# A change to a kernel

A Trainium2 kernel in raw Bass. Each change is traced through the code before it is run; then its result is given, and at the end why.

## The inputs

From the reference program:

~~~python
kernel_name = 'mk_cond_seq_d2_seqx_r4_29cc88'
~~~

The reference program's inputs, by name, type and shape:

~~~text
x: float32 [2, 1024, 288]
cond_1152: float32 [2, 288]
L0_cond_P: float32 [288, 64]
L0_cond_W: float32 [2016, 288]
L0_cond_b: float32 [2016]
L1_cond_qkv_w: float32 [288, 864]
L1_cond_qkv_b: float32 [864]
L1_cond_proj_w: float32 [288, 288]
L1_cond_proj_b: float32 [288]
L1_cond_fc1_w: float32 [288, 1152]
L1_cond_fc1_b: float32 [1152]
L1_cond_fc2_w: float32 [1152, 288]
L1_cond_fc2_b: float32 [288]
L1_cond_ada_w: float32 [288, 1728]
L1_cond_ada_b: float32 [1728]
~~~

## The kernel

This version passes the check below. Parts that the changes do not touch are left out, as marked.

~~~python
from contextlib import ExitStack
import concourse.bass as bass
from concourse import mybir
F32 = mybir.dt.float32
F16 = mybir.dt.float16
ALU = mybir.AluOpType
ACT = mybir.ActivationFunctionType
AX = mybir.AxisListType
B, T, D = 2, 1024, 288
R = 64
H, DH = 16, 18
MLP = 4 * D
P = 128
NT = B * T // P
CH = 512
NCH = B * T // CH
TPC = CH // P
# ... lines 18 to 25 stand in the diff
def build(nc, x, c, pmat, wskew, bskew, qkv_w, qkv_b, proj_w, proj_b, fc1_w, fc1_b, fc2_w, fc2_b, ada_w, ada_b, out):
    with ExitStack() as ctx:
        def sb(name, shape, dt=F32):
            return ctx.enter_context(nc.sbuf_tensor(name, shape, dt))
        def sem(name):
            return ctx.enter_context(nc.semaphore(name))
        psum = ctx.enter_context(nc.psum_tensor("psum", [P, 8, 512], F32))
        bank = [psum[:, i, :] for i in range(8)]
        X = sb("X", [P, NT, D])
# ... lines 35 to 54 stand in the diff
        ident = sb("ident", [P, P])
        ones = sb("ones", [P, P])
        scratch = sb("scratch", [P, 9320])
        used = [0]
        def part(rows, *dims):
            n = 1
            for d in dims:
                n *= d
            a = scratch[0:rows, used[0]:used[0] + n]
            used[0] += n
            if len(dims) == 2:
                a = a.rearrange("p (a b) -> p a b", a=dims[0])
            if len(dims) == 3:
# ... lines 68 to 80 stand in the diff
        SC = part(P, 4, 3, B)
        sc = SC[:, 3]
# ... lines 83 to 99 stand in the diff
        T1 = part(P, R)
        NTs = part(P, R)
        ST = sb("ST", [P, 2, 8, NT])
        MV = sb("MV", [P, 2, NT, 2])
        BN = sb("BN", [P, 2, 6])
        FOUR = sb("FOUR", [1, P], F16)
        SELV = sb("SELV", [P, DH], F16)
# ... lines 107 to 112 left out
        XN = scratch[:, o:o + 2 * TPC * DX].rearrange("p (a t n) -> p a t n", a=2, t=TPC)
# ... lines 114 to 116 left out
        HT = scratch[:, o:o + 5 * CH].bitcast(F16).rearrange("p (a s n) -> p a s n", a=2, s=5)
        o += 5 * CH
        QS = scratch[:, o:o + 4 * CH].bitcast(F16).rearrange("p (a s n) -> p a s n", a=4, s=2)
        assert o + 4 * CH <= 9320
        QKT = [big[:, 14336:22528].bitcast(F16).rearrange("p (w c) -> p w c", w=2),
               big[:, 0:8192].bitcast(F16).rearrange("p (w c) -> p w c", w=2)]
        VT = big[:, 8192:12288].bitcast(F16)
        E = big[:, 12288:12288 + 3 * CH].rearrange("p (a n) -> p a n", a=3)
        CST = big[:, 12288 + 3 * CH:14336].bitcast(F16)
        MASKQ, MASKK = CST[0:8, 0:CH], CST[0:9, CH:2 * CH]
        AO = stage[:, 0:NT * D].rearrange("p (b a e c d) -> p b a e c d", b=B, a=8, e=2, c=8)
        GT = [big[:, 0:NF * CH].bitcast(F16).rearrange("p (s f n) -> p s f n", s=2, f=NF),
# ... lines 129 to 149 stand in the diff
        delta_ready, x_rot = sem("delta_ready"), sem("x_rot")
        weights = sem("weights")
        mod_part = sem("mod_part")
        bn_s, stats, root2, scales = sem("bn_s"), sem("stats"), sem("root2"), sem("scales")
        ht_ones = sem("ht_ones")
        xn_ready, tr_ready, t32_ready, cast_done, split_done = (
            sem(n) for n in ("xn_ready", "tr_ready", "t32_ready", "cast_done", "split_done"))
        qk_ready, qk_high, qk_low = sem("qk_ready"), sem("qk_high"), sem("qk_low")
        qk_out = [sem(f"qk_out{i}") for i in range(4)]
        att_const = sem("att_const")
        att_rows = [sem(f"att_rows{i}") for i in range(2)]
        qk_in = [sem(f"qk_in{i}") for i in range(NCH)]
        v_in = [sem(f"v_in{i}") for i in range(NCH)]
        max_in = [sem(f"max_in{i}") for i in range(NCH)]
        mx_ready, mx_used, mx_half = sem("mx_ready"), sem("mx_used"), sem("mx_half")
        s_ready, exp_done = sem("s_ready"), sem("exp_done")
        vg_psum, vg_ready, pv_ready, o_sum, o_norm = (sem(n) for n in ("vg_psum", "vg_ready", "pv_ready", "o_sum", "o_norm"))
        proj_ready, proj_mul, x_mid = sem("proj_ready"), sem("proj_mul"), sem("x_mid")
        fc1_ready, gelu_sb, g_high, g_low = sem("fc1_ready"), sem("gelu_sb"), sem("g_high"), sem("g_low")
        fc2_ready, y_mul, y_ready = sem("fc2_ready"), sem("y_mul"), sem("y_ready")
# ... lines 170 to 194 stand in the diff
        FB = [bank[2], bank[3], bank[4]]
        YB = [bank[5], bank[6]]
        PARTS = ((0, 0, P), (1, 1, P), (2, 0, P), (3, 1, P), (0, 2, P), (1, 3, P), (4, 4, 98))
        MT = [(126 * m, min(126, 3 * D - 126 * m)) for m in range(7)]
# ... lines 199 to 204 left out
        MROWS = HALVES + 8
        LEAD = 22
        BEHIND = 2
        def operand(n, w, u, g, rows):
            r = R * (n % 2)
            return QKT[n // 2][r:r + rows, w, 4 * u + g:4 * u + g + 64 * P - 63:64]
        block = ctx.enter_context(nc.Block())
        @block.sync
        def _(sp):
            for b, (r0, n) in enumerate(BLK):
                sp.dma_start(PS[0:n, b, :], pmat[r0:r0 + n, :]).then_inc(in_p, 16)
# ... lines 216 to 239 stand in the diff
                    sp.wait_ge(qk_low, idx + 1)
                    sp.dma_start(qkd[:, n, f0:f0 + k, :].rearrange("c f n -> f c n"), QS[0:k, idx % 4, :, :]).then_inc(qk_out[idx % 4], 16)
                for j in range(4):
                    sp.wait_ge(qk_out[j], 16 * len(range(j, NQ * (n + 1), 4)))
            def rows_in(dst, r, n, half, w, s_):
                sp.dma_start(dst[r:r + DH, :].rearrange("p (h c) -> p h c", h=H),
                             qkd[half, n, D * w:D * w + D, :].rearrange("(h d) c -> d h c", h=H)).then_inc(s_, 16)
# ... lines 247 to 253 left out
            def const_rows(n):
                r = R * (n % 2) + HALVES
                for w, k, src in ((0, 8, MASKQ), (1, 9, MASKK)):
                    sp.dma_start(QKT[n // 2][r:r + k, w, :].rearrange("p (h c) -> p h c", h=H),
                                 src.unsqueeze(1).broadcast_to([k, H, CH])).then_inc(att_rows[n // 2], 16)
            def max_row(n):
                sp.wait_ge(mx_half, n + 1)
                r = R * (n % 2) + MROWS
                sp.dma_start(QKT[n // 2][r:r + 1, 0, :].rearrange("p (j u) -> p j u", j=P), MR[:, n, :]).then_inc(max_in[n], 16)
            sp.wait_ge(att_const, 1)
            sp.wait_ge(fill_done, NFILL)
            const_rows(0)
# ... lines 266 to 276 stand in the diff
            qk_rows(2)
            halves_out(3)
            qk_rows(3)
            max_row(0)
            sp.wait_ge(vg_psum, 4)
            v_rows(2)
            max_row(1)
            sp.wait_ge(vg_psum, 8)
            v_rows(3)
            max_row(2)
            max_row(3)
            for t in range(NT):
                sp.wait_ge(y_ready, t + 1)
# ... lines 290 to 296 stand in the diff
            def chain(ins):
                steps[0] += 1
                ins.then_inc(pool_step, 1)
                pool.wait_ge(pool_step, steps[0])
            pool.memset(CT[:, :, :], 0.0).then_inc(ct_clear, 1)
            chain(pool.memset(ident[:, :], 0.0))
            chain(pool.memset(below[:, :], -1.0))
            chain(pool.affine_select(out=ident[:, :], in_=ident[:, :], compare_op=ALU.not_equal, fill=1.0, base=0,
# ... lines 305 to 322 stand in the diff
            chain(pool.memset(lowrow[64:P, :], -1.0))
            chain(pool.affine_select(out=lowrow[96:P, :], in_=lowrow[96:P, :], compare_op=ALU.not_equal, fill=0.0, base=0,
                                     pattern=[[0, 1]], channel_multiplier=1))
            chain(pool.tensor_copy(SELV[:, :], ident[:, 0:DH]))
            for j in (DH, R, R + DH):
# ... lines 328 to 339 stand in the diff
                r = slice(0, 98)
                chain(pool.tensor_scalar(src[r, 2, :], src[r, 2, :], FINE, None, ALU.mult))
# ... lines 342 to 354 stand in the diff
                sel = pool.affine_select(out=dst.rearrange("p (m c) -> p m c", m=8), in_=dst.rearrange("p (m c) -> p m c", m=8),
                                         compare_op=keep, fill=0.0, base=0, pattern=[[-1, 8], [0, 64]], channel_multiplier=1)
                chain(sel) if dst is MASKQ else sel.then_inc(att_const, 1)
        @block.tensor
        def _(pe):
            pe.wait_ge(consts, 1)
            pe.wait_ge(in_p, 48)
# ... lines 362 to 453 stand in the diff
                    pe.wait_ge(g_new, k + 1)
                    if k >= 2:
# ... lines 456 to 477 stand in the diff
            mm.then_inc(rot_psum, 1)
# ... lines 479 to 491 stand in the diff
                if t >= 2:
                    pe.wait_ge(x_rot, t - 1)
                pe.matmul(FILL[t % 2][:, 0:D], ZT[:, P * t:P * t + P], ROT[:, t // 8, :], start=True, stop=True).then_inc(delta_ready, 1)
            def turn(n):
                pe.wait_ge(xn_ready, n + 1)
                for b, (r0, k) in enumerate(BLK):
# ... lines 498 to 500 left out
                    for j in range(TPC):
                        rows = 96 if b == 2 else P
                        mm = pe.transpose(f[0:rows, P * j:P * j + P], XN[:, n % 2, j, r0:r0 + rows], ident[:, :])
                    mm.then_inc(tr_ready, 1)
            def qkv(n):
# ... lines 506 to 508 left out
                for m, (f0, k) in enumerate(MT):
# ... lines 510 to 512 left out
                    for p_, (a_, w_, r) in enumerate(PARTS):
                        mm = pe.matmul(QB[idx % 2][0:k, :], WQ[0:r, w_, f0:f0 + k], HT[0:r, n % 2, a_, :], start=(p_ == 0), stop=(p_ == 6))
# ... lines 515 to 520 left out
            def maxima(s_):
# ... lines 522 to 527 left out
                for g in range(4):
                    mm = pe.matmul(MXB[s_ % 2][:, P * g:P * g + P], operand(n, 0, u, g, MROWS), operand(n, 1, u, g, MROWS),
# ... lines 530 to 577 left out
            def project(n):
# ... lines 579 to 581 left out
                for j in range(TPC):
# ... lines 583 to 585 left out
                    for p_, (a_, w_, r) in enumerate(PARTS):
                        mm = pe.matmul(QB[t % 2][:, 0:D], HT[0:r, n % 2, a_, P * j:P * j + P], WP[0:r, w_, :], start=(p_ == 0), stop=(p_ == 6))
# ... lines 588 to 593 left out
            def fc1(n):
# ... lines 595 to 597 left out
                for m in range(NF):
# ... lines 599 to 601 left out
                    for p_, (a_, w_, r) in enumerate(PARTS):
                        mm = pe.matmul(FB[idx % 3], W1[0:r, w_, P * m:P * m + P], HT[0:r, n % 2, a_, :], start=(p_ == 0), stop=(p_ == 6))
                    mm.then_inc(fc1_ready, 1)
            def fc2(n):
# ... lines 606 to 610 left out
                for j in range(TPC):
# ... lines 612 to 614 left out
                    cols = slice(P * j, P * j + P)
                    for half in range(2):
                        pe.matmul(YB[t % 2][:, 0:D], FOUR[:, :], B2[:, half, :], start=(half == 0), stop=False)
                    for f in range(NF):
                        for a_, w_ in ((0, 0), (1, 0), (0, 1)):
                            mm = pe.matmul(YB[t % 2][:, 0:D], g[:, a_, f, cols], W2[:, w_, f, :], start=False, stop=(f == NF - 1 and w_ == 1))
# ... lines 621 to 627 left out
                    fc2(n - 1)
            fc2(3 * NCH - 1)
        @block.scalar
# ... lines 631 to 691 stand in the diff
            def turn_out(n, l):
                for b in range(3):
                    idx = 3 * n + b
# ... lines 695 to 697 left out
                    rows = 96 if b == 2 else P
                    batch = (n % NCH) // 2
                    src, dst = TRB[idx % 2][0:rows, :], T32[0:rows, idx % 2, :]
                    if l == 0:
                        src = src.rearrange("p (a m v) -> p a m v", a=TPC, m=8)
                        dst = dst.rearrange("p (m a v) -> p a m v", a=TPC, m=8)
                    if l is None:
                        cp = act.mul(dst, src, FINE)
                    else:
                        cp = act.activation(dst, src, ACT.Identity,
                                            scale=MOD[0:rows, 2 * l + 1, b, batch:batch + 1], bias=MOD[0:rows, 2 * l, b, batch:batch + 1])
# ... lines 709 to 755 left out
        def _(dve):
            dve.wait_ge(gram, 1)
            dve.wait_ge(consts, 1)
            dve.tensor_copy(G[:, 0:R], MISC[0:R, 0:R]).then_inc(g_new, 1)
            dve.tensor_copy(A[:, :], PS[0:R, 0, :]).then_inc(a_new, 1)
            dve.wait_ge(g_new, 1)
            dve.wait_ge(a_new, 1)
            def silu_cond():
                dve.wait_ge(silu_e, 1)
                dve.tensor_scalar(SC[:, 1], SC[:, 0], 1.0, None, ALU.add).then_inc(silu_e, 1)
                dve.wait_ge(silu_e, 2)
# ... lines 767 to 819 stand in the diff
            def stat(l, t):
                idx = NT * l + t
                if t >= 2 or l:
                    dve.wait_ge(bn_s, 2 * idx - 2)
                dve.bn_stats(BN[:, t % 2, :], X[:, t, :]).then_inc(bn_s, 1)
# ... lines 825 to 987 left out
def kernel(**inputs):
# ... lines 989 to 994 left out
    for name in _INS:
        a = _np.ascontiguousarray(inputs[name])
        arrays[f"in_{name}_dram"] = a
        args.append(nc.dram_tensor(f"in_{name}_dram", a.shape, _mybir.dt.from_np(a.dtype), kind="ExternalInput").ap())
    args.append(nc.dram_tensor("out_0_dram", (2, 1024, 288), _mybir.dt.float32, kind="ExternalOutput").ap())
# ... lines 1000 to 1002 left out
~~~

## The check

Each version is built for the chip and then run in the instruction-level simulator with its race detector on. The run must end, and the outputs must be finite and agree with the reference within bounds. A version can fail by a data race, a semaphore race, a deadlock, NaN or inf, wrong values, a read of memory that it has not written, or a refusal by the build. The simulator fills memory that was never written with NaN and refuses most reads of bytes that still belong to an earlier tile. The race detector takes semaphore waits and drains, with what follows from them, as order. Queue order serves between TensorE's matmuls and transposes, except in the row-tile case below; on another engine it does not order a compute instruction's write after an earlier compute instruction's read, whatever the distance. It also counts as data races, when nothing orders them, two engines on one PSUM bank and 32-partition quadrant, reads included; two matmuls from different row tiles of one tiling mode into one bank and quadrant; and two Pool instructions in which different Q7 cores both read or both write the same 16 partitions, the cores being counted from each operand's start partition. A wait on an engine's compute instruction covers its earlier compute instructions. Most reads of SBUF or PSUM bytes last written under another tensor's name are refused, padding included.

## Change 1, to the kernel above

~~~diff
--- before.py
+++ after.py
@@ -18,8 +18,8 @@
 BLK = ((0, 128), (128, 128), (256, 32))
 NF = MLP // P
 NSKEW = R * (R - 1) // 2
-WROWS = 126
-WTILES = NSKEW // WROWS
+WTILES = 16
+WROWS = NSKEW // WTILES
 SQUARINGS = 16
 FINE = 64.0
 EPS = 1e-6
@@ -35,20 +35,24 @@
         big = sb("big", [P, 22528])
         WL = big[0:WROWS, 0:WTILES * D].rearrange("p (t n) -> p t n", t=WTILES)
         o = WTILES * D
-        WT = big[:, o:o + 3 * (NSKEW + 1)].rearrange("p (b n) -> p b n", b=3)
-        o += 3 * (NSKEW + 1)
         ADA = big[:, o:o + 18 * D].rearrange("p (b n) -> p b n", b=3)
+        o += 18 * D
+        SWP = big[:, o:o + 3 * D].rearrange("p (b n) -> p b n", b=3)
+        o += 3 * D
+        SW1 = big[:, o:o + 12 * D].rearrange("p (b n) -> p b n", b=3)
+        o += 12 * D
+        SCB = big[0:WROWS, o:o + 6 * D].rearrange("p (s b n) -> p s b n", s=3, b=B)
+        assert o + 6 * D <= 22528 - 3 * B * T
         XT = big[:, 22528 - 3 * B * T:22528].rearrange("p (b t) -> p b t", b=3)
         stage = sb("stage", [P, 18 * D])
         SWQ = stage[:, 0:9 * D].rearrange("p (b n) -> p b n", b=3)
         SW2 = stage[:, 9 * D:18 * D].rearrange("p (b n) -> p b n", b=NF)
-        SWP = big[:, 0:3 * D].rearrange("p (b n) -> p b n", b=3)
-        SW1 = big[:, 3 * D:15 * D].rearrange("p (b n) -> p b n", b=3)
+        CB = stage[0:WROWS, 9 * D:11 * D].rearrange("p (b n) -> p b n", b=B)
+        JUNK = stage[0:WROWS, 11 * D:15 * D].rearrange("p (a n) -> p a n", a=4)
         WQ = sb("WQ", [P, 5, 3 * D], F16)
         WP = sb("WP", [P, 5, D], F16)
         W1 = sb("W1", [P, 5, MLP], F16)
         W2 = sb("W2", [P, 2, NF, D], F16)
-        SB2 = big[0:1, 15 * D:16 * D]
         B2 = sb("B2", [1, 2, D], F16)
         GATE = sb("GATE", [P, 2, B, D])
         MOD = sb("MOD", [P, 4, 3, B])
@@ -68,13 +72,15 @@
                 a = a.rearrange("p (a b c) -> p a b c", a=dims[0], b=dims[1])
             return a
         ZT = part(R, B * T)
-        ROW = part(1, NSKEW + 1)
+        SB2 = part(1, D)
+        VR = part(WROWS, 2, B, WTILES)
+        BR = part(WROWS, WTILES)
         ADAB = part(1, 6 * D)
         ROT = part(R, B, D)
         below = part(R, R)
         lowrow = sb("lowrow", [P, 1])
         TWO = part(P, P)
-        MI = part(P, 3, P)
+        II = part(P, P)
         PS = part(P, 3, R)
         PT2 = part(P, D)
         CT = part(P, 3, B)
@@ -83,17 +89,16 @@
         G = part(R, 2 * R)
         A = part(R, R)
         RI = part(R, R)
-        HALF = part(R, R)
+        SG = part(R, R)
         RHO = part(R, R)
         ROWS = part(R, 4, R)
         CG = part(R, R)
         CA = part(R, R)
         RA = part(R, R)
-        TR = part(R, 2, R)
+        DJ = part(R, 2, R)
         dg = part(R, 8)
         V2 = part(P, R)
-        LT = part(R, B, R)
-        LM = part(R, B, R)
+        UP = part(R, B, R)
         NEGI = part(R, R)
         XX = part(P, 2 * R)
         YY = part(P, 2, 2 * R)
@@ -129,21 +134,25 @@
               big[:, NF * CH:2 * NF * CH].bitcast(F16).rearrange("p (s f n) -> p s f n", s=2, f=NF)]
         G32 = big[:, 2 * NF * CH:2 * NF * CH + 2 * CH].rearrange("p (a n) -> p a n", a=2)
         YT = big[:, 2 * (NF + 1) * CH:2 * (NF + 1) * CH + 6 * D].rearrange("p (a n) -> p a n", a=6)
+        vd = nc.dram_tensor("skew_entries", [B, NSKEW], F32, kind="Internal").ap()
         qkd = nc.dram_tensor("qkv_halves", [2, NCH, 3 * D, CH], F16, kind="Internal").ap()
-        in_p, in_c, in_w, in_row, in_ada, in_adab, in_wt = (sem(n) for n in ("in_p", "in_c", "in_w", "in_row", "in_ada", "in_adab", "in_wt"))
+        in_p, in_c, in_cb, in_w, in_br, in_ada, in_adab = (sem(n) for n in ("in_p", "in_c", "in_cb", "in_w", "in_br", "in_ada", "in_adab"))
+        in_wq, in_wp, in_w1, in_w2 = (sem(n) for n in ("in_wq", "in_wp", "in_w1", "in_w2"))
         in_x = [sem(f"in_x{i}") for i in range(NCH)]
         consts = sem("consts")
         pool_step = sem("pool_step")
         ct_clear = sem("ct_clear")
         silu_e = sem("silu_e")
         silu = sem("silu")
+        cb_e, cb_done = sem("cb_e"), sem("cb_done")
+        v_sum, v_all, v_out_done, up_clear, up_in = sem("v_sum"), sem("v_all"), sem("v_out_done"), sem("up_clear"), sem("up_in")
         gram = sem("gram")
         state0 = sem("state0")
         piv_row, piv_inv, gcoef, g_new = sem("piv_row"), sem("piv_inv"), sem("gcoef"), sem("g_new")
         rho_ready, row_ready = sem("rho_ready"), sem("row_ready")
-        a_row, a_sum, a_piv, acoef, a_new, a_sign = sem("a_row"), sem("a_sum"), sem("a_piv"), sem("acoef"), sem("a_new"), sem("a_sign")
+        a_row, a_piv, acoef, a_new, a_sign = sem("a_row"), sem("a_piv"), sem("acoef"), sem("a_new"), sem("a_sign")
         fill_ready, fill_done = sem("fill_ready"), sem("fill_done")
-        skew_raw, skew_sb, skew_low, skew_psum, skew_ready = sem("skew_raw"), sem("skew_sb"), sem("skew_low"), sem("skew_psum"), sem("skew_ready")
+        skew_psum, skew_ready = sem("skew_psum"), sem("skew_ready")
         exp_psum, exp_sb = sem("exp_psum"), sem("exp_sb")
         diag, root, basis = sem("diag"), sem("root"), sem("basis")
         rot_psum, rot_sb = sem("rot_psum"), sem("rot_sb")
@@ -170,25 +179,26 @@
         y_out = [sem(f"y_out{i}") for i in range(6)]
         xn_main = sem("xn_main")
         PIV = [bank[0], bank[1]]
-        AROW = bank[2]
+        AROW = [bank[2], bank[5]]
         FILL = [bank[3], bank[4]]
-        SKEW = bank[5]
         EXPM = bank[6]
         MISC = bank[7]
-        FPT, FW, FX, FZ, FG, FM = 0, 1, 13, 25, 29, 33
-        NFILL = 34
-        fill_step = {1: [0]}
-        for n in range(12):
-            fill_step.setdefault(2 + n, []).append(FW + n)
-            fill_step.setdefault(20 + n, []).append(FX + n)
-        for n in range(4):
-            fill_step.setdefault(36 + 4 * n, []).append(FZ + n)
-            fill_step.setdefault(53 + 2 * n, []).append(FG + n)
-        fill_step.setdefault(61, []).append(FM)
-        SKEW_AT = 15
-        EXP_AT = SKEW_AT + R // 4 + 1
-        NEXP = 4 + SQUARINGS
+        FPT, FM = 0, 1 + 4 * NCH
+        FG = FM + 1
+        NFILL = FG + 4
+        pieces = [(FPT, p_) for p_ in range(2)]
+        for n in range(1, FM):
+            pieces += [(n, p_) for p_ in range(6 if n % 4 == 0 else 4)]
+        pieces += [(FM, p_) for p_ in range(12)]
+        last_piece = {n: i for i, (n, _) in enumerate(pieces)}
+        FIRST = 5
+        PER = 3
+        V_AT = 4
+        V_PER = 2
+        EXP_AT = 38
+        NEXP = 3 + SQUARINGS
         LAG = 2
+        assert FIRST + len(pieces) // PER < R + LAG
         TRB = [bank[0], bank[1]]
         QB = [bank[2], bank[3]]
         MXB, SB, VB, PO = [bank[0], bank[1]], [bank[2], bank[3]], bank[4], [bank[5], bank[6]]
@@ -216,24 +226,34 @@
             sp.wait_ge(ct_clear, 1)
             for b, (r0, n) in enumerate(BLK):
                 sp.dma_start(CT[0:n, b, :], c[:, r0:r0 + n].rearrange("b p -> p b"), allow_slow_non_contiguous=True).then_inc(in_c, 16)
-            sp.dma_start(WL, wskew.rearrange("(t p) n -> p t n", p=WROWS)).then_inc(in_w, 16)
-            sp.dma_start(ROW[:, 1:], bskew.rearrange("(a n) -> a n", a=1)).then_inc(in_row, 16)
+            sp.dma_start(CB, c.unsqueeze(0).broadcast_to([WROWS, B, D])).then_inc(in_cb, 16)
+            sp.dma_start(WL, wskew.rearrange("(p t) n -> p t n", p=WROWS)).then_inc(in_w, 16)
             for i in range(NCH):
                 b, a = divmod(TPC * i, 8)
                 sp.dma_start(X[:, TPC * i:TPC * i + TPC, :], x[b].rearrange("(p a) d -> p a d", a=8)[:, a:a + TPC, :]).then_inc(in_x[i], 16)
+            sp.dma_start(BR, bskew.rearrange("(p t) -> p t", p=WROWS)).then_inc(in_br, 16)
+            def staged(w, bias, dst, s_):
+                sp.dma_start(dst[:, 0:2, :], w[0:2 * P, :].rearrange("(b p) n -> p b n", p=P)).then_inc(s_, 16)
+                for g in range(3):
+                    sp.dma_start(dst[32 * g:32 * g + 32, 2, :], w[2 * P:D, :]).then_inc(s_, 16)
+                for g in range(2):
+                    sp.dma_start(dst[96 + g:97 + g, 2, :], bias.rearrange("(a n) -> a n", a=1)).then_inc(s_, 16)
+            staged(qkv_w, qkv_b, SWQ, in_wq)
             sp.dma_start(ADAB[:, :], ada_b.rearrange("(a n) -> a n", a=1)).then_inc(in_adab, 16)
             for b, (r0, n) in enumerate(BLK):
                 sp.dma_start(ADA[0:n, b, :], ada_w[r0:r0 + n, :]).then_inc(in_ada, 16)
-            for w, bias, dst in ((qkv_w, qkv_b, SWQ), (proj_w, proj_b, SWP), (fc1_w, fc1_b, SW1)):
-                if w is proj_w:
-                    sp.wait_ge(fill_done, FX)
-                sp.dma_start(dst[:, 0:2, :], w[0:2 * P, :].rearrange("(b p) n -> p b n", p=P)).then_inc(in_wt, 16)
-                for g in range(3):
-                    sp.dma_start(dst[32 * g:32 * g + 32, 2, :], w[2 * P:D, :]).then_inc(in_wt, 16)
-                for g in range(2):
-                    sp.dma_start(dst[96 + g:97 + g, 2, :], bias.rearrange("(a n) -> a n", a=1)).then_inc(in_wt, 16)
-            sp.dma_start(SW2, fc2_w.rearrange("(b p) n -> p b n", p=P)).then_inc(in_wt, 16)
-            sp.dma_start(SB2[:, :], fc2_b.rearrange("(a n) -> a n", a=1)).then_inc(in_wt, 16)
+            sp.wait_ge(v_all, 1)
+            sp.dma_start(vd.rearrange("b (p t) -> p b t", p=WROWS), VR[:, 1]).then_inc(v_out_done, 16)
+            sp.wait_ge(v_out_done, 16)
+            sp.wait_ge(up_clear, 1)
+            for i in range(R - 1):
+                at = i * (2 * R - 1 - i) // 2
+                sp.dma_start(UP[i:i + 1, :, i + 1:R], vd[:, at:at + R - 1 - i].unsqueeze(0),
+                             allow_slow_non_contiguous=True).then_inc(up_in, 16)
+            sp.dma_start(SW2, fc2_w.rearrange("(b p) n -> p b n", p=P)).then_inc(in_w2, 16)
+            sp.dma_start(SB2[:, :], fc2_b.rearrange("(a n) -> a n", a=1)).then_inc(in_w2, 16)
+            staged(proj_w, proj_b, SWP, in_wp)
+            staged(fc1_w, fc1_b, SW1, in_w1)
             def halves_out(n):
                 for m, (f0, k) in enumerate(MT):
                     idx = NQ * n + m
@@ -266,11 +286,11 @@
             const_rows(1)
             halves_out(0)
             qk_rows(0)
+            sp.wait_ge(weights, 8)
             v_rows(0)
             halves_out(1)
             qk_rows(1)
             v_rows(1)
-            sp.wait_ge(weights, 6)
             const_rows(2)
             const_rows(3)
             halves_out(2)
@@ -290,7 +310,6 @@
                 sp.dma_start(out[t // 8].rearrange("(p a) d -> p a d", a=8)[:, t % 8, :], YT[:, t % 6, :]).then_inc(y_out[t % 6], 16)
             for j in range(6):
                 sp.wait_ge(y_out[j], 16 * len(range(j, NT, 6)))
-        N_WT = 16 * (3 * 6 + 2)
         @block.gpsimd
         def _(pool):
             steps = [0]
@@ -305,18 +324,15 @@
                                      pattern=[[-1, P]], channel_multiplier=1))
             chain(pool.affine_select(out=below[:, :], in_=below[:, :], compare_op=ALU.is_gt, fill=0.0, base=0,
                                      pattern=[[-1, R]], channel_multiplier=1))
-            chain(pool.memset(WT[:, :, 0:1], 0.0))
-            chain(pool.memset(ROW[:, 0:1], 0.0))
             chain(pool.memset(ones[:, :], 1.0))
             pool.tensor_copy(G[:, R:2 * R], ident[0:R, 0:R]).then_inc(consts, 1)
             pool.wait_ge(consts, 1)
             chain(pool.tensor_scalar(TWO[:, :], ident[:, :], 2.0, None, ALU.mult))
             chain(pool.tensor_scalar(NEGI[:, :], ident[0:R, 0:R], -1.0, None, ALU.mult))
-            for m in range(3):
-                for g in range(2):
-                    for h in range(2):
-                        chain(pool.tensor_scalar(MI[R * g:R * g + R, m, R * h:R * h + R],
-                                                 ident[R * g:R * g + R, R * g:R * g + R], 4.0 - m, None, ALU.mult))
+            pool.memset(UP[:, :, :], 0.0).then_inc(up_clear, 1)
+            for g in range(2):
+                for h in range(2):
+                    chain(pool.tensor_copy(II[R * g:R * g + R, R * h:R * h + R], ident[R * g:R * g + R, R * g:R * g + R]))
             pool.memset(MOD[:, :, :, :], 0.0).then_inc(consts, 1)
             pool.wait_ge(consts, 2)
             chain(pool.memset(lowrow[:, :], 0.0))
@@ -328,12 +344,8 @@
                 chain(pool.tensor_tensor(SELV[:, :], SELV[:, :], ident[:, j:j + DH], ALU.add))
             chain(pool.memset(VG[:, :, :, DH:DH + 1], 1.0))
             chain(pool.memset(FOUR[:, :], FINE))
-            pool.wait_ge(skew_sb, 2)
-            for b in range(B):
-                pool.affine_select(out=LM[:, b, :], in_=LT[:, b, :], compare_op=ALU.is_gt, fill=0.0, base=0,
-                                   pattern=[[-1, R]], channel_multiplier=1).then_inc(skew_low, 1)
-            pool.wait_ge(in_wt, N_WT)
-            for src, dst, n in ((SWQ, WQ, 3 * D), (SWP, WP, D), (SW1, W1, MLP)):
+            for src, dst, n, s_ in ((SWQ, WQ, 3 * D, in_wq), (SWP, WP, D, in_wp), (SW1, W1, MLP, in_w1)):
+                pool.wait_ge(s_, 96)
                 chain(pool.tensor_scalar(src[:, 0:2, :], src[:, 0:2, :], FINE, None, ALU.mult))
                 chain(pool.tensor_copy(dst[:, 0:2, :], src[:, 0:2, :]))
                 pool.tensor_tensor(dst[:, 2:4, :], src[:, 0:2, :], dst[:, 0:2, :], ALU.subtract).then_inc(weights, 1)
@@ -342,13 +354,13 @@
                 chain(pool.tensor_copy(dst[r, 4, :], src[r, 2, :]))
                 chain(pool.tensor_scalar(dst[r, 4, :], dst[r, 4, :], lowrow[r, :], None, ALU.mult))
                 pool.tensor_tensor(dst[r, 4, :], src[r, 2, :], dst[r, 4, :], ALU.add).then_inc(weights, 1)
+            pool.wait_ge(in_w2, 32)
             chain(pool.tensor_scalar(SW2, SW2, FINE, None, ALU.mult))
             chain(pool.tensor_copy(W2[:, 0], SW2))
             pool.tensor_tensor(W2[:, 1], SW2, W2[:, 0], ALU.subtract).then_inc(weights, 1)
             chain(pool.tensor_scalar(SB2[:, :], SB2[:, :], FINE, None, ALU.mult))
             chain(pool.tensor_copy(B2[:, 0], SB2[:, :]))
             pool.tensor_tensor(B2[:, 1], SB2[:, :], B2[:, 0], ALU.subtract).then_inc(weights, 1)
-            pool.wait_ge(fill_done, NFILL)
             chain(pool.memset(MASKK, MROW))
             for dst, value, keep in ((MASKQ, MASK[0], ALU.is_equal), (MASKK[0:8], MASK[1], ALU.not_equal)):
                 chain(pool.memset(dst, value))
@@ -362,92 +374,68 @@
             for b, (r0, n) in enumerate(BLK):
                 mm = pe.matmul(MISC[0:R, 0:R], PS[0:n, b, :], PS[0:n, b, :], start=(b == 0), stop=(b == 2))
             mm.then_inc(gram, 1)
-            def filler(n):
-                if n >= 2:
+            def filler(n, p_):
+                f = FILL[n % 2]
+                if p_ == 0 and n >= 2:
                     pe.wait_ge(fill_done, n - 1)
-                f = FILL[n % 2]
                 if n == FPT:
-                    for g in range(2):
-                        for b, (r0, k) in enumerate(BLK):
-                            mm = pe.matmul(f[R * g:R * g + R, r0:r0 + k], PS[0:k, b, :], ident[0:k, 0:k], start=True, stop=True)
-                elif n < FX:
-                    q, b = divmod(n - FW, 3)
-                    if n == FW:
-                        pe.wait_ge(in_w, 16)
-                    r0, k = BLK[b]
-                    for j in range(4):
-                        mm = pe.transpose(f[0:k, WROWS * j:WROWS * j + WROWS], WL[:, 4 * q + j, r0:r0 + k], ident[0:WROWS, 0:WROWS])
-                elif n < FZ:
-                    i, b = divmod(n - FX, 3)
-                    if b == 0:
+                    for b, (r0, k) in enumerate(BLK):
+                        mm = pe.matmul(f[R * p_:R * p_ + R, r0:r0 + k], PS[0:k, b, :], ident[0:k, 0:k], start=True, stop=True)
+                elif n < FM and n % 4:
+                    i, b = divmod(n - 1, 4)
+                    if b == 0 and p_ == 0:
                         pe.wait_ge(in_x[i], 16)
                     r0, k = BLK[b]
-                    for j in range(TPC):
-                        mm = pe.transpose(f[0:k, P * j:P * j + P], X[:, TPC * i + j, r0:r0 + k], ident[:, :])
-                elif n < FG:
-                    i = n - FZ
-                    pe.wait_ge(fill_done, FX + 3 * i + 3)
-                    for b, (r0, k) in enumerate(BLK):
-                        mm = pe.matmul(f[0:R, :], PS[0:k, b, :], XT[0:k, b, CH * i:CH * i + CH], start=(b == 0), stop=(b == 2))
+                    mm = pe.transpose(f[0:k, P * p_:P * p_ + P], X[:, TPC * i + p_, r0:r0 + k], ident[:, :])
                 elif n < FM:
-                    g, b = divmod(n - FG, 2)
-                    if n == FG:
+                    i = n // 4 - 1
+                    if p_ == 0:
+                        pe.wait_ge(fill_done, n)
+                    half, b = divmod(p_, 3)
+                    r0, k = BLK[b]
+                    c0 = CH * i + CH // 2 * half
+                    mm = pe.matmul(f[0:R, CH // 2 * half:CH // 2 * (half + 1)], PS[0:k, b, :], XT[0:k, b, c0:c0 + CH // 2], start=(b == 0), stop=(b == 2))
+                else:
+                    if p_ == 0:
                         pe.wait_ge(in_ada, 48)
                         pe.wait_ge(in_adab, 16)
                         pe.wait_ge(silu, 1)
-                    cols = slice((2 + 3 * g) * D, (3 + 3 * g) * D)
+                    v, mb = divmod(p_, 3)
+                    c0, m = BLK[mb]
+                    o_ = f[0:m, (v * 3 + mb) * B:(v * 3 + mb) * B + B]
+                    c0 += (0, 1, 3, 4)[v] * D
                     for kb, (r0, k) in enumerate(BLK):
-                        pe.matmul(f[:, 0:D], sc[0:k, kb, b:b + 1].broadcast_to([k, P]), ADA[0:k, kb, cols], start=(kb == 0), stop=False)
-                    mm = pe.matmul(f[:, 0:D], ones[0:1, :], ADAB[:, cols], start=False, stop=True)
-                else:
-                    for v, vec in enumerate((0, 1, 3, 4)):
-                        for mb, (c0, m) in enumerate(BLK):
-                            for rep in range(3 if mb == 2 else 1):
-                                o_ = f[32 * rep:32 * rep + m, (v * 3 + mb) * B:(v * 3 + mb) * B + B]
-                                cols = slice(vec * D + c0, vec * D + c0 + m)
-                                for kb, (r0, k) in enumerate(BLK):
-                                    pe.matmul(o_, ADA[0:k, kb, cols], sc[0:k, kb, :], start=(kb == 0), stop=False)
-                                mm = pe.matmul(o_, ADAB[:, cols], ones[0:1, 0:B], start=False, stop=True)
-                mm.then_inc(fill_ready, 1)
-            def skew_rows(q):
-                if q == 0:
-                    pe.wait_ge(fill_done, FX)
-                    pe.wait_ge(silu, 1)
-                    pe.wait_ge(in_row, 16)
-                for i in range(4 * q, 4 * q + 4):
-                    at = i * (2 * R - 1 - i) // 2 - i
-                    o_ = SKEW[0:R, B * i:B * i + B]
-                    for kb, (r0, k) in enumerate(BLK):
-                        pe.matmul(o_, WT[0:k, kb, at:at + R], sc[0:k, kb, :], start=(kb == 0), stop=False)
-                    mm = pe.matmul(o_, ROW[:, at:at + R], ones[0:1, 0:B], start=False, stop=True)
-                if q == R // 4 - 1:
-                    mm.then_inc(skew_raw, 1)
+                        pe.matmul(o_, ADA[0:k, kb, c0:c0 + m], sc[0:k, kb, :], start=(kb == 0), stop=False)
+                    mm = pe.matmul(o_, ADAB[:, c0:c0 + m], ones[0:1, 0:B], start=False, stop=True)
+                if pieces[last_piece[n]] == (n, p_):
+                    mm.then_inc(fill_ready, 1)
+            def gate(n):
+                f = FILL[n % 2]
+                pe.wait_ge(fill_done, n - 1)
+                g, b = divmod(n - FG, 2)
+                cols = slice((2 + 3 * g) * D, (3 + 3 * g) * D)
+                for kb, (r0, k) in enumerate(BLK):
+                    pe.matmul(f[:, 0:D], sc[0:k, kb, b:b + 1].broadcast_to([k, P]), ADA[0:k, kb, cols], start=(kb == 0), stop=False)
+                pe.matmul(f[:, 0:D], ones[0:1, :], ADAB[:, cols], start=False, stop=True).then_inc(fill_ready, 1)
             def skew_matrix():
                 pe.wait_ge(consts, 2)
-                pe.wait_ge(skew_low, 2)
+                pe.wait_ge(up_in, 16 * (R - 1))
                 for b in range(B):
                     o_ = EXPM[R * b:R * b + R, 0:R]
-                    pe.matmul(o_, LM[:, b, :], ident[0:R, 0:R], start=True, stop=False)
-                    mm = pe.matmul(o_, NEGI[:, :], LM[:, b, :], start=False, stop=True)
+                    pe.matmul(o_, ident[0:R, 0:R], UP[:, b, :], start=True, stop=False)
+                    mm = pe.matmul(o_, UP[:, b, :], NEGI[:, :], start=False, stop=True)
                 mm.then_inc(skew_psum, 1)
             def exp_step(n):
                 if n == 0:
-                    pe.wait_ge(consts, 2)
                     pe.wait_ge(skew_ready, 2)
-                else:
-                    pe.wait_ge(exp_sb, n)
-                src = YY[:, (n + 1) % 2, :]
+                pe.wait_ge(exp_sb, n + 1)
+                src = YY[:, n % 2, :]
                 for b in range(B):
                     g = slice(R * b, R * b + R)
                     for h in range(2):
                         cols = slice(R * h, R * h + R)
-                        if n < 3:
-                            pe.matmul(EXPM[g, cols], ident[g, g], MI[g, n, cols], start=True, stop=False)
-                        elif n >= 4:
-                            pe.matmul(EXPM[g, cols], TWO[g, g], src[g, cols], start=True, stop=False)
-                        lhs = (XX if n < 4 else src)[g, R - R * h:2 * R - R * h]
-                        rhs = ident[g, g] if n == 0 else src[g, cols]
-                        mm = pe.matmul(EXPM[g, cols], lhs, rhs, start=(n == 3), stop=True)
+                        lhs = (XX if n < 3 else src)[g, R - R * h:2 * R - R * h]
+                        mm = pe.matmul(EXPM[g, cols], lhs, src[g, cols], start=True, stop=True)
                 mm.then_inc(exp_psum, 1)
             for k in range(R + LAG):
                 if k < R:
@@ -456,22 +444,28 @@
                         pe.wait_ge(row_ready, k - 1)
                     pe.matmul(PIV[k % 2][0:R, k:R + k + 1], ident[0:R, k:k + 1].broadcast_to([R, R]), G[:, k:R + k + 1],
                               start=True, stop=True).then_inc(piv_row, 1)
+                own = pieces[max(0, PER * (k - FIRST)):max(0, PER * (k - FIRST + 1))]
+                for n, p_ in own[:1]:
+                    filler(n, p_)
                 j = k - LAG
-                if j >= 0:
+                if 0 <= j < R - 1:
+                    one = ident[0:R, j:j + 1].broadcast_to([R, R])
+                    pe.wait_ge(row_ready, j + 1)
+                    pe.matmul(AROW[j % 2][0:R, j:R], one, ROWS[:, j % 4, j:R], start=True, stop=False)
                     pe.wait_ge(a_new, j + 1)
-                    pe.matmul(AROW[0:R, j:R], ident[0:R, j:j + 1].broadcast_to([R, R]), A[:, j:R],
-                              start=True, stop=True).then_inc(a_row, 1)
-                for n in fill_step.get(k, ()):
-                    filler(n)
-                if SKEW_AT <= k < SKEW_AT + R // 4:
-                    skew_rows(k - SKEW_AT)
+                    pe.matmul(AROW[j % 2][0:R, j:R], NEGI[:, j:j + 1].broadcast_to([R, R]), A[:, j:R], start=False, stop=False)
+                    pe.wait_ge(a_sign, j + 1)
+                    pe.matmul(AROW[j % 2][0:R, j:R], SG[:, j:j + 1].broadcast_to([R, R]), A[:, j:R],
+                              start=False, stop=True).then_inc(a_row, 1)
+                for n, p_ in own[1:]:
+                    filler(n, p_)
                 if k == EXP_AT:
                     skew_matrix()
                 if EXP_AT < k <= EXP_AT + NEXP:
                     exp_step(k - EXP_AT - 1)
             pe.wait_ge(basis, 2)
-            pe.wait_ge(exp_sb, NEXP)
-            last = YY[:, (NEXP + 1) % 2, :]
+            pe.wait_ge(exp_sb, NEXP + 1)
+            last = YY[:, NEXP % 2, :]
             for b in range(B):
                 g = slice(R * b, R * b + R)
                 mm = pe.matmul(EXPM[g, 0:R], last[g, R:2 * R], V2[g, :], start=True, stop=True)
@@ -479,13 +473,15 @@
             pe.wait_ge(rot_sb, 1)
             for b in range(B):
                 g = slice(R * b, R * b + R)
-                mm = pe.matmul(SKEW[g, 0:R], T1[g, :], V2[g, :], start=True, stop=True)
+                mm = pe.matmul(MISC[g, 0:R], T1[g, :], V2[g, :], start=True, stop=True)
             mm.then_inc(rot_psum, 1)
             pe.wait_ge(rot_sb, 2)
             for b in range(B):
                 g = slice(R * b, R * b + R)
                 mm = pe.matmul(PIV[b][0:R, 0:D], NTs[g, :], PT2[g, :], start=True, stop=True)
             mm.then_inc(rot_psum, 1)
+            for n in range(FG, NFILL):
+                gate(n)
             pe.wait_ge(rot_sb, 4)
             pe.wait_ge(fill_done, NFILL)
             for t in range(NT):
@@ -631,61 +627,55 @@
         def _(act):
             act.wait_ge(in_c, 48)
             act.activation(SC[:, 0], CT[:, :, :], ACT.Exp, scale=-1.0).then_inc(silu_e, 1)
+            act.wait_ge(in_cb, 16)
+            act.activation(SCB[:, 0], CB, ACT.Exp, scale=-1.0).then_inc(cb_e, 1)
+            act.wait_ge(cb_e, 1)
+            act.activation(SCB[:, 1], SCB[:, 0], ACT.Copy, bias=1.0).then_inc(cb_e, 1)
             def fill_out(n):
                 act.wait_ge(fill_ready, n + 1)
                 f = FILL[n % 2]
                 if n == FPT:
                     cp = act.copy(PT2[:, :], f[:, 0:D])
-                elif n < FX:
-                    q, b = divmod(n - FW, 3)
-                    k = BLK[b][1]
-                    cp = act.copy(WT[0:k, b, 1 + 4 * WROWS * q:1 + 4 * WROWS * (q + 1)], f[0:k, 0:4 * WROWS])
-                elif n < FZ:
-                    i, b = divmod(n - FX, 3)
+                elif n < FM and n % 4:
+                    i, b = divmod(n - 1, 4)
                     k = BLK[b][1]
                     cp = act.copy(XT[0:k, b, CH * i:CH * i + CH], f[0:k, :])
-                elif n < FG:
-                    i = n - FZ
+                elif n < FM:
+                    i = n // 4 - 1
                     cp = act.copy(ZT[:, CH * i:CH * i + CH], f[0:R, :])
-                elif n < FM:
+                elif n == FM:
+                    act.wait_ge(consts, 2)
+                    fv = f[:, 0:24].rearrange("p (v m b) -> p v m b", v=4, b=B)
+                    for q in range(2):
+                        cp = act.activation(MOD[:, q:4:2, 0:2, :], fv[:, q:4:2, 0:2, :], ACT.Copy, scale=FINE, bias=FINE * q)
+                        for rep in range(3):
+                            cp = act.activation(MOD[32 * rep:32 * rep + 32, q:4:2, 2, :], fv[0:32, q:4:2, 2, :], ACT.Copy, scale=FINE, bias=FINE * q)
+                            if rep < 2 or q == 0:
+                                cp.then_inc(mod_part, 1)
+                else:
                     g, b = divmod(n - FG, 2)
                     cp = act.mul(GATE[:, g, b, :], f[:, 0:D], 1.0 / (FINE * FINE))
-                else:
-                    act.wait_ge(consts, 2)
-                    fv = f[:, 0:24].rearrange("p (v m b) -> p v m b", v=4, b=B)
-                    for v in range(4):
-                        for m, rows in ((slice(0, 2), P), (slice(2, 3), 96)):
-                            cp = act.activation(MOD[0:rows, v, m, :], fv[0:rows, v, m, :], ACT.Copy, scale=FINE,
-                                                bias=FINE if v % 2 else 0.0)
-                            if (v, rows) != (3, 96):
-                                cp.then_inc(mod_part, 1)
                 cp.then_inc(fill_done, 1)
             for k in range(R + LAG + 1):
-                if k < R:
+                if k < R - 1:
                     act.wait_ge(piv_inv, k + 1)
-                    act.activation(RHO[:, k:k + 1], RI[:, k:k + 1], ACT.Sqrt, scale=4.0).then_inc(rho_ready, 1)
+                    act.activation(RHO[:, k:k + 1], RI[:, k:k + 1], ACT.Sqrt, scale=1.0).then_inc(rho_ready, 1)
                     act.wait_ge(rho_ready, k + 1)
                     act.wait_ge(g_new, k + 2)
                     if k >= 4:
                         act.wait_ge(a_new, k - 2)
                     act.activation(ROWS[:, k % 4, k:R], PIV[k % 2][0:R, k:R], ACT.Copy, scale=RHO[:, k:k + 1]).then_inc(row_ready, 1)
-                for n in fill_step.get(k - 1, ()):
-                    fill_out(n)
-                if k == SKEW_AT + R // 4:
-                    act.wait_ge(skew_raw, 1)
-                    sk = SKEW[0:R, 0:B * R].rearrange("p (i b) -> p b i", b=B)
-                    for b in range(B):
-                        act.copy(LT[:, b, :], sk[:, b, :]).then_inc(skew_sb, 1)
+                for n, i in last_piece.items():
+                    if FIRST + i // PER == k - 1:
+                        fill_out(n)
                 if k == EXP_AT + 1:
                     act.wait_ge(skew_psum, 1)
                     for h in range(2):
                         act.mul(XX[:, R * h:R * h + R], EXPM[:, 0:R], (1 - 2 * h) * 2.0 ** -SQUARINGS).then_inc(skew_ready, 1)
-                if EXP_AT + 1 < k <= EXP_AT + 1 + NEXP:
-                    n = k - EXP_AT - 2
-                    act.wait_ge(exp_psum, n + 1)
-                    act.mul(YY[:, n % 2, :], EXPM[:, 0:2 * R], 1.0 / (4 - n) if n < 3 else 1.0).then_inc(exp_sb, 1)
             act.wait_ge(diag, 2)
             act.activation(dg[:, 2:3], dg[:, 0:1], ACT.Sqrt, scale=1.0).then_inc(root, 1)
+            for n in range(FG, NFILL):
+                fill_out(n)
             def norm_root(l):
                 act.wait_ge(stats, l + 1)
                 act.activation(ST[:, l, 1, :], ST[:, l, 0, :], ACT.Sqrt).then_inc(root2, 1)
@@ -767,53 +757,93 @@
                 dve.reciprocal(SC[:, 2], SC[:, 1]).then_inc(silu_e, 1)
                 dve.wait_ge(silu_e, 3)
                 dve.tensor_tensor(SC[:, 3], SC[:, 2], CT[:, :, :], ALU.mult).then_inc(silu, 1)
+            def silu_rows():
+                dve.wait_ge(cb_e, 2)
+                dve.reciprocal(SCB[:, 2], SCB[:, 1]).then_inc(cb_e, 1)
+                dve.wait_ge(cb_e, 3)
+                dve.tensor_tensor(SCB[:, 2], SCB[:, 2], CB, ALU.mult).then_inc(cb_done, 1)
+            def skew_entries(t):
+                if t == 0:
+                    dve.wait_ge(in_w, 16)
+                    dve.wait_ge(cb_done, 1)
+                for b in range(B):
+                    n = B * t + b
+                    if n >= 4:
+                        dve.wait_ge(v_sum, n - 3)
+                    dve.tensor_tensor_reduce(JUNK[:, n % 4, :], WL[:, t, :], SCB[:, 2, b, :], 1.0, 0.0, ALU.mult, ALU.add,
+                                             VR[:, 0, b, t:t + 1]).then_inc(v_sum, 1)
+            def sign(j):
+                dve.scalar_tensor_tensor(out=SG[:, j:j + 1], in0=A[:, j:j + 1], scalar=0.0, in1=TWO[0:R, j:j + 1],
+                                         op0=ALU.is_ge, op1=ALU.mult).then_inc(a_sign, 1)
+            def exp_out(n):
+                dst = YY[:, (n + 1) % 2, :]
+                if n == -1:
+                    dve.wait_ge(skew_ready, 2)
+                    op = dve.scalar_tensor_tensor(out=dst, in0=XX[:, :], scalar=0.25, in1=II[:, :], op0=ALU.mult, op1=ALU.add)
+                else:
+                    dve.wait_ge(exp_psum, n + 1)
+                    if n < 2:
+                        op = dve.scalar_tensor_tensor(out=dst, in0=EXPM[:, 0:2 * R], scalar=1.0 / (3 - n), in1=II[:, :], op0=ALU.mult, op1=ALU.add)
+                    elif n == 2:
+                        op = dve.tensor_copy(dst, EXPM[:, 0:2 * R])
+                    else:
+                        dve.wait_ge(exp_sb, n + 1)
+                        op = dve.scalar_tensor_tensor(out=dst, in0=YY[:, n % 2, :], scalar=2.0, in1=EXPM[:, 0:2 * R], op0=ALU.mult, op1=ALU.add)
+                op.then_inc(exp_sb, 1)
+            dve.wait_ge(consts, 2)
+            sign(0)
             for k in range(R + LAG):
-                g, j = k < R, k - LAG
-                if g:
+                j = k - LAG
+                if k < R:
                     dve.wait_ge(piv_row, k + 1)
                     dve.reciprocal(RI[:, k:k + 1], PIV[k % 2][0:R, k:k + 1]).then_inc(piv_inv, 1)
-                if j >= 0:
-                    dve.wait_ge(a_row, j + 1)
-                    dve.tensor_scalar(HALF[:, j:j + 1], AROW[0:R, j:j + 1], 0.0, 0.5, ALU.is_ge, ALU.subtract).then_inc(a_sign, 1)
-                if g:
+                if k < R - 1:
                     dve.wait_ge(piv_inv, k + 1)
                     dve.tensor_scalar(CG[:, k:k + 1], G[:, k:k + 1], RI[:, k:k + 1], below[:, k:k + 1], ALU.mult, ALU.mult).then_inc(gcoef, 1)
-                if j >= 0:
-                    dve.wait_ge(row_ready, j + 1)
-                    dve.wait_ge(a_sign, j + 1)
-                    dve.scalar_tensor_tensor(out=TR[:, j % 2, j:R], in0=ROWS[:, j % 4, j:R], scalar=HALF[:, j:j + 1],
-                                             in1=AROW[0:R, j:R], op0=ALU.mult, op1=ALU.add).then_inc(a_sum, 1)
-                if g:
                     dve.wait_ge(gcoef, k + 1)
                     dve.scalar_tensor_tensor(out=G[:, k + 1:R + k + 1], in0=PIV[k % 2][0:R, k + 1:R + k + 1], scalar=CG[:, k:k + 1],
                                              in1=G[:, k + 1:R + k + 1], op0=ALU.mult, op1=ALU.add).then_inc(g_new, 1)
-                if j >= 0:
-                    dve.wait_ge(a_sum, j + 1)
-                    dve.reciprocal(RA[:, j:j + 1], TR[:, j % 2, j:j + 1]).then_inc(a_piv, 1)
+                if 0 <= j < R - 1:
+                    dve.wait_ge(a_row, j + 1)
+                    dve.reciprocal(RA[:, j:j + 1], AROW[j % 2][0:R, j:j + 1]).then_inc(a_piv, 1)
                     dve.wait_ge(a_piv, j + 1)
                     dve.tensor_scalar(CA[:, j:j + 1], A[:, j:j + 1], RA[:, j:j + 1], below[:, j:j + 1], ALU.mult, ALU.mult).then_inc(acoef, 1)
                     dve.wait_ge(acoef, j + 1)
-                    lo = min(j + 1, R - 1)
-                    dve.scalar_tensor_tensor(out=A[:, lo:R], in0=TR[:, j % 2, lo:R], scalar=CA[:, j:j + 1],
-                                             in1=A[:, lo:R], op0=ALU.mult, op1=ALU.add).then_inc(a_new, 1)
+                    dve.scalar_tensor_tensor(out=A[:, j + 1:R], in0=AROW[j % 2][0:R, j + 1:R], scalar=CA[:, j:j + 1],
+                                             in1=A[:, j + 1:R], op0=ALU.mult, op1=ALU.add).then_inc(a_new, 1)
+                    dve.wait_ge(a_new, j + 2)
+                    sign(j + 1)
                 if k == 2:
                     silu_cond()
-            dve.wait_ge(a_new, R + 1)
-            for n, src in ((0, RI), (1, HALF)):
-                dve.tensor_tensor_reduce(TR[:, n, :], src[:, :], ident[0:R, 0:R], 1.0, 0.0, ALU.mult, ALU.add, dg[:, n:n + 1]).then_inc(diag, 1)
+                    silu_rows()
+                if V_AT <= k < V_AT + WTILES:
+                    skew_entries(k - V_AT)
+                if k == V_AT + WTILES:
+                    dve.wait_ge(v_sum, B * WTILES)
+                    dve.wait_ge(in_br, 16)
+                    dve.tensor_tensor(VR[:, 1], VR[:, 0], BR.unsqueeze(1).broadcast_to([WROWS, B, WTILES]), ALU.add).then_inc(v_all, 1)
+                if EXP_AT < k <= EXP_AT + NEXP + 1:
+                    exp_out(k - EXP_AT - 2)
+            if EXP_AT + NEXP + 1 >= R + LAG:
+                exp_out(NEXP - 1)
+            dve.wait_ge(a_sign, R)
+            dve.wait_ge(piv_inv, R)
+            for n, src in ((0, RI), (1, SG)):
+                dve.tensor_tensor_reduce(DJ[:, n, :], src[:, :], ident[0:R, 0:R], 1.0, 0.0, ALU.mult, ALU.add, dg[:, n:n + 1]).then_inc(diag, 1)
             dve.wait_ge(root, 1)
             dve.wait_ge(diag, 2)
             dve.reciprocal(dg[:, 3:4], dg[:, 2:3]).then_inc(root, 1)
             dve.wait_ge(root, 2)
             dve.tensor_scalar(dg[:, 4:5], dg[:, 3:4], dg[:, 0:1], dg[:, 2:3], ALU.mult, ALU.add).then_inc(root, 1)
-            dve.wait_ge(root, 3)
-            dve.wait_ge(g_new, R + 1)
+            dve.tensor_scalar(dg[:, 5:6], dg[:, 1:2], 0.5, 0.5, ALU.mult, ALU.subtract).then_inc(root, 1)
+            dve.wait_ge(root, 4)
+            dve.wait_ge(g_new, R)
             for g in range(2):
-                dve.tensor_scalar(V2[R * g:R * g + R, :], G[:, R:2 * R], dg[:, 4:5], dg[:, 1:2], ALU.mult, ALU.mult).then_inc(basis, 1)
+                dve.tensor_scalar(V2[R * g:R * g + R, :], G[:, R:2 * R], dg[:, 4:5], dg[:, 5:6], ALU.mult, ALU.mult).then_inc(basis, 1)
             dve.wait_ge(rot_psum, 1)
             dve.tensor_copy(T1[:, :], EXPM[:, 0:R]).then_inc(rot_sb, 1)
             dve.wait_ge(rot_psum, 2)
-            dve.tensor_copy(NTs[:, :], SKEW[:, 0:R]).then_inc(rot_sb, 1)
+            dve.tensor_copy(NTs[:, :], MISC[:, 0:R]).then_inc(rot_sb, 1)
             dve.wait_ge(rot_psum, 3)
             for b in range(B):
                 dve.tensor_copy(ROT[:, b, :], PIV[b][0:R, 0:D]).then_inc(rot_sb, 1)
~~~

### Trace

1. The diff, hunk by hunk.
 - Constants: WTILES = 16, WROWS = 2016 // 16.
 - `big` / `stage`: WT goes; ADA, SWP, SW1, SCB are placed; CB and JUNK share `stage` with SW2.
 - Scratch parts: SB2, VR, BR, II, SG, DJ, UP come; ROW, MI, HALF, TR, LT, LM go.
 - Names: DRAM `vd`; semaphores in_cb, in_br, in_wq, in_wp, in_w1, in_w2, cb_e, cb_done, v_sum, v_all, v_out_done, up_clear, up_in.
 - Banks and schedule: AROW on banks 2 and 5, `pieces`, FIRST, PER, V_AT, EXP_AT, NEXP.
 - SP: new loads, the `vd` round trip, UP rows, staged weights, a moved `weights` wait.
 - Pool: UP clear, II, per-weight waits; LM and the NFILL wait go.
 - PE: `filler(n, p_)`, `gate`, a three-matmul pivot row, skew and exponential steps.
 - ACT: SCB, `fill_out`, fills placed by `last_piece`.
 - DVE: skew entries, sign, exp_out, new diagonal finish.

2. Space in `big`. WL ends at 16·288 = 4608. ADA ends at 9792, SWP at 10656, SW1 at 14112, SCB at 15840. XT starts at 22528 − 6144 = 16384. `assert o + 6 * D <= 22528 - 3 * B * T` holds. WROWS is still 126.

3. `stage` sharing. JUNK slot n % 4 is reused after `dve.wait_ge(v_sum, n - 3)`: for n = 4 that is v_sum 1 (n = 0 finished), for n = 31 it is 28 (n = 27 finished). The SW2 load follows `sp.wait_ge(v_all, 1)`, and v_all follows `dve.wait_ge(v_sum, B * WTILES)` = 32 and cb_done. CB and JUNK are finished before SW2 lands.

4. MASKK lies at f32 columns 14080 to 14336 of `big`, over the end of SW1 and the start of SCB. Can Pool write it too early now that its NFILL wait is gone? Pool's own SW1 reads come earlier and later `chain` waits cover them. SCB[:, 0] was read before cb_e 2, hence before v_all, and Pool waited on in_w1, whose DMAs SP issued after v_all. This is ordered.

5. UP. SP waits up_clear before the 63 row loads, and each adds 16. `pe.wait_ge(up_in, 16 * (R - 1))` takes the full total, so no partial DMA count can meet it. `vd` is read only after v_out_done reaches 16, its full count. Row i = 0 starts at 0 with 63 entries and row 62 starts at 62·65/2 = 2015 with 1 entry, inside 2016.

6. The piece list. FPT has 2 pieces (indices 0, 1). Fill 1 has indices 2 to 5, fill 2 has 6 to 9, fill 3 has 10 to 13, fill 4 (4 % 4 == 0) has 14 to 19. FM = 17, FG = 18, NFILL = 22, and the total is 2 + 48 + 24 + 12 = 86. The assert gives 5 + 28 < 66.

7. Which PE trip issues what: `own = pieces[max(0, PER * (k - FIRST)):...]`. Trip 5 takes 0 to 2, trip 6 takes 3 to 5, trip 7 takes 6 to 8, trip 8 takes 9 to 11, trip 9 takes 12 to 14. Trip 9 therefore holds (3,2), (3,3) and (4,0).

8. ACT side. `if FIRST + i // PER == k - 1: fill_out(n)`. Fill 0 (i = 1) is evacuated at ACT trip 6, fill 1 (i = 5) at trip 7, fill 2 (i = 9) at trip 9, fill 3 (i = 13, 5 + 4 = 9) at trip 10.

9. Ordinary bank reuse: `if p_ == 0 and n >= 2: pe.wait_ge(fill_done, n - 1)`. Piece (2,0) at PE trip 7 needs fill_done 1, supplied at ACT trip 6. Piece (3,0) at PE trip 8 needs 2, supplied at ACT trip 7. Both close. Piece (4,0) at PE trip 9 first needs 3, supplied at ACT trip 9, whose pivot wait is piv_inv 10. PE trip 9 issues its pivot matmul before its fillers, so that closes too.

10. Piece (4,0) has a second wait. It enters `elif n < FM:` with `if p_ == 0: pe.wait_ge(fill_done, n)`, so it needs fill_done ≥ 4. The fourth increment is that of `fill_out(3)`, at ACT trip 10. Can ACT reach it while PE stands in trip 9?

11. ACT trip 10 begins with `act.wait_ge(piv_inv, k + 1)`, that is 11, ahead of its fills. piv_inv 11 comes from the reciprocal of DVE trip 10, behind `dve.wait_ge(piv_row, k + 1)`, also 11. piv_row 11 comes from the `PIV[k % 2]` matmul at the top of PE trip 10. PE is still at (4,0) in trip 9, and nothing later in its program can be issued past that wait. The cycle is PE trip 9 → fill_done 4 → ACT trip 10 → piv_inv 11 → DVE trip 10 → piv_row 11 → PE trip 10.

12. Does anything break the cycle? piv_row has one increment per PE trip and piv_inv one per DVE trip, so 11 cannot come early. fill_done rises once per `fill_out` through `cp.then_inc(fill_done, 1)`, and fills 0 to 2 give 3. Splitting `own[:1]` from `own[1:]` moves pieces only inside the trip: (4,0) is the third piece and still precedes trip 10. ACT also wants g_new 12 in trip 10, which is further away still. Timing plays no part.

13. Is PE trip 9 reachable? The A-side work of trip 9 is j = 7, needing row_ready 8, a_new 8 and a_sign 8. These come from ACT trip 7 and DVE trip 8, where j = 6 gives a_new 8 and sign(7). DVE's early waits for cb_e and in_w are fed by DMAs and ACT preamble work independent of PE. The program therefore reaches the wait in (4,0), or stops earlier by another fault.

14. Remaining places. SB2 now sits at scratch columns 2048 to 2336, in the scratch that XN, HT and QS overlay later. The starting offset and the DVE writes of XN are in left-out lines, so no order against Pool's SB2 reads can be judged. AROW on bank 5 and MISC for the second rotation product are used apart in time by the printed semaphores. exp_out reads one PSUM input and one SBUF input, which is legal for VectorE. None of these is met before trip 9 of the pivot loop.

15. Weighing. The circular wait of steps 10 to 12 holds on every schedule and early in the kernel: the projection piece of fill 4 shares a PE trip with the last piece of fill 3, while ACT evacuates fill 3 only behind the next pivot. The possible SB2 overlay race is uncertain and later. The forecast is a deadlock.

Verdict before the run: it deadlocks (chance of passing: 4 in 100).

### Result

The version deadlocked.

~~~text
DeadlockException: Deadlock detected!
simulate(): machine quiescent with 34 timeline(s) still parked — deadlock:
  core 0 I-384: parked on SemWait { wait: SyncWait { sync_type: semaphore, id: 108, ant_name: Some("in_wp"), wait_mode: sem_ge_imm, wait_value: Some(96), wait_reg: None }, receive_overhead_ns: 35 }
  core 0 I-3988: parked on SemWait { wait: SyncWait { sync_type: semaphore, id: 130, ant_name: Some("piv_inv"), wait_mode: sem_ge_imm, wait_value: Some(11), wait_reg: None }, receive_overhead_ns: 8 }
  core 0 I-5054: parked on SemWait { wait: SyncWait { sync_type: semaphore, id: 129, ant_name: Some("piv_row"), wait_mode: sem_ge_imm, wait_value: Some(11), wait_reg: None }, receive_overhead_ns: 7 }
[cut]
~~~

## Trying a fix

Steps 10 and 11 found it: I-3988 waits for piv_inv 11 and I-5054 for piv_row 11, while piece (4,0) holds PE trip 9. The groups repeat every 18 pieces, so (8,0), (12,0) and (16,0) share the slip; shifting trips by one piece mends all four.

~~~diff
--- before.py
+++ after.py
@@ -445,5 +445,5 @@
                     pe.matmul(PIV[k % 2][0:R, k:R + k + 1], ident[0:R, k:k + 1].broadcast_to([R, R]), G[:, k:R + k + 1],
                               start=True, stop=True).then_inc(piv_row, 1)
-                own = pieces[max(0, PER * (k - FIRST)):max(0, PER * (k - FIRST + 1))]
+                own = pieces[max(0, PER * (k - FIRST) - 1):max(0, PER * (k - FIRST + 1) - 1)]
                 for n, p_ in own[:1]:
                     filler(n, p_)
@@ -667,5 +667,5 @@
                     act.activation(ROWS[:, k % 4, k:R], PIV[k % 2][0:R, k:R], ACT.Copy, scale=RHO[:, k:k + 1]).then_inc(row_ready, 1)
                 for n, i in last_piece.items():
-                    if FIRST + i // PER == k - 1:
+                    if FIRST + (i + 1) // PER == k - 1:
                         fill_out(n)
                 if k == EXP_AT + 1:
~~~

Index 13 ends trip 9 and index 14 opens trip 10, whose pivot matmul precedes its fillers, so ACT trip 10 can supply fill_done 4. The other three projections align alike. Reuse of the banks still closes: (3,0) in trip 8 needs the evacuation in ACT trip 8. The last piece falls in trip 33. What remains is a fault hidden by the early stop, chiefly SB2 in scratch against the later XN overlay, which rests on left-out lines. Chance of passing: 69 in 100.

The patched version failed with a data race.

~~~text
RaceCondition: Single-core race (core 0)
WRITE(scratch) without proper synchronization with prior op READ(scratch) which is Pool instruction #56, but this WRITE is only synchronized with Pool instructions through #20.
Prior Instruction I-419 :  PL TensorTensor wait:S[pool_step]>=39 out=[dt.float16@B2_set+288:[[576, 1], [1, 288]]] in=[dt.float32@scratch_set+2048:[[9320, 1], [1, 288]], dt.float16@B2_set:[[576, 1], [1, 288]]] op=AluOpType.subtract  update:S[weights]++1
[cut]
~~~

### A second try, on top of the first

The first fault is gone: the kernel now gets past the pivot loop, and a race that the deadlock hid shows. I-419, Pool instruction #56, forms B2[:, 1] and reads scratch columns 2048 to 2336, which are SB2 since the change made it `part(1, D)`. A later write to scratch is ordered only behind Pool #20. The writer is cut from the message; it is likely the DVE write of the XN overlay. The change moved SB2 out of `big`, while its conversion runs last among Pool's weights. A repair needs either a wait before the overlay or a place outside it. `big` has 15840 to 16384 free, and SB2 fits in 15840 to 16128. QKT[0] covers these columns later, but `const_rows(0)` and `qk_rows(0)` follow att_const, which Pool raises after all its SB2 work. This place needs no wait in the left-out lines.

~~~diff
--- before.py
+++ after.py
@@ -43,5 +43,7 @@
         o += 12 * D
         SCB = big[0:WROWS, o:o + 6 * D].rearrange("p (s b n) -> p s b n", s=3, b=B)
-        assert o + 6 * D <= 22528 - 3 * B * T
+        o += 6 * D
+        SB2 = big[0:1, o:o + D]
+        assert o + D <= 22528 - 3 * B * T
         XT = big[:, 22528 - 3 * B * T:22528].rearrange("p (b t) -> p b t", b=3)
         stage = sb("stage", [P, 18 * D])
@@ -73,5 +75,4 @@
             return a
         ZT = part(R, B * T)
-        SB2 = part(1, D)
         VR = part(WROWS, 2, B, WTILES)
         BR = part(WROWS, WTILES)
~~~

SB2 no longer shares scratch, so Pool's late reads cannot meet the overlay. In `big` it ends at 16128, below XT at 16384, and its first later overwrite waits for att_const. The other scratch parts move down by 288 columns; Pool's printed accesses to them all come early, and the rest are drained through PE before normalization, though the overlay's start rests on left-out lines. A third fault in the untested later phases is the main risk. Chance of passing: 80 in 100.

The patched version passed the check.

The run confirms both repairs together. The shift alone did not pass, the move of `SB2` was not run alone, and the patched version was not run on a chip. The shift cures the circular wait and moves every third piece one trip later. The move of `SB2` cures the race and gives up only its place in scratch. The second try says that the other scratch parts move down by 288 columns; `ZT`, which is placed before `SB2`, stays where it was, and only the parts after `SB2` move. That the second writer is the XN overlay stays a guess at left-out lines. The shift relies on groups of 18 pieces, a multiple of `PER`.

## Why change 1 failed

Two rules decide the case, both read from the code. In-order programs must not wait on each other in a circle: an increment that ACT gives behind a later pivot cannot feed a wait of the PE trip before that pivot. The first kernel kept this wait safe by distance: FX fills at steps 20 to 31, FZ from 36. A chip would hang too, since nothing in the cycle depends on timing (not run).

The second fault is a matter of placement. Bytes may be written under an overlaid name only after every reader of the old name is ordered before the write. In the first kernel `SB2` lay in `big`, and its late Pool reads were followed by `att_const`, behind which SP's copies into `QKT[1]`, over those columns, stand. In scratch no such wait stood between those reads and the later write.

The trace in hindsight. The forecast was right, by the real cause. Steps 10 and 11 decided it, with steps 6 to 8 supplying the piece and trip numbers. Step 14 is false in two side remarks. Its close, "None of these is met before trip 9 of the pivot loop", does not hold for AROW on bank 5: `AROW[j % 2]` takes that bank at j = 1, in PE trip 3. It also says "exp_out reads one PSUM input and one SBUF input"; `exp_out(-1)` reads `XX` and `II`, both SBUF, and n = 2 is a `tensor_copy` with one PSUM input. The `SB2` doubt in step 14 proved real once the deadlock was gone: the first try's run reported a race on those reads. The patched version keeps `SB2` in `big`, columns 15840 to 16128.

To carry over. When filler work is cut into pieces spread over loop trips, find for each piece's wait the place where the other engine gives that increment, and check that nothing this engine must pass to get there needs work that the waiting engine issues only after the wait. When a buffer moves into memory that is overlaid later, check that its last reader is ordered before the overlay's first write.
